# Gated cross-attention with layer norms, then expert-choice mixture-of-experts feed-forward layer

A Trainium2 kernel in raw Bass, and a series of changes to it. Each change is traced through the code, then its result is given.

The attention phase runs steps i from -1 to 16; a step projects row i + 1 (`P`), attends row i over 16 head turns (`A`) and finishes row i - 1 (`U`). The tensor engine places the fills of `FILLS` alternately in the two `W` banks. The scalar and vector engines evacuate each fill, often as a high part and a low remainder, under the counts of `filled` and `drained`. gpsimd applies most of the layer norms, and sync moves rows by DMA. An expert phase then gathers 512 tokens a pass, two passes for each of 8 experts, applies the feed-forward layer and scatter-adds the gated result; explicit semaphores order everything.

## The inputs

The reference program's inputs, by name, type and shape:

~~~text
x: float32 [16, 256, 512]
ctx_1024: float32 [16, 256, 512]
g_xattn: float32 [1]
g_ffn: float32 [1]
L0_xattn_wq_w: float32 [512, 512]
L0_xattn_wq_b: float32 [512]
L0_xattn_wk_w: float32 [512, 512]
L0_xattn_wk_b: float32 [512]
L0_xattn_wv_w: float32 [512, 512]
L0_xattn_wv_b: float32 [512]
L0_xattn_wo_w: float32 [512, 512]
L0_xattn_wo_b: float32 [512]
L0_ffn_Wr: float32 [512, 8]
L0_ffn_W1: float32 [8, 512, 2048]
L0_ffn_b1: float32 [8, 2048]
L0_ffn_W2: float32 [8, 2048, 512]
L0_ffn_b2: float32 [8, 512]
~~~

## The kernel

This version passes the check below. Parts that the changes do not touch are left out, as marked.

~~~python
from contextlib import ExitStack
import concourse.bass as bass
from concourse import mybir
ALU = mybir.AluOpType
ACT = mybir.ActivationFunctionType
AX = mybir.AxisListType.X
F32 = mybir.dt.float32
F32R = mybir.dt.float32r
BF16 = mybir.dt.bfloat16
I32 = mybir.dt.int32
U32 = mybir.dt.uint32
P = 128
BATCH, SEQ, D = 16, 256, 512
HEADS = 16
DH = D // HEADS
HPB = P // DH
KB = D // P
TPB = SEQ // P
N = BATCH * SEQ
EXPERTS = 8
TOPK = max(4, -(-N * 2 // EXPERTS))
DI = 2048
HB = DI // P
SCALE = float(DH) ** -0.5
EPS = 1e-5
MASKED = -1e30
ROW = D + EXPERTS
SLOTS = 512
PASSES = TOPK // SLOTS
STILES = SLOTS // P
CHUNKS = P // EXPERTS
CHUNK = N // CHUNKS
NS = TOPK // P
STACK = (("hi", "hi", "lo"), ("hi", "lo", "hi"))
VW = DH + 1
FILLS = [("CT0", "P", 0), ("Q2", "A", 0), ("CT1", "P", 1), ("Q3", "A", 1), ("XT0", "P", 2), ("K0", "P", 2),
         ("AT0", "U", 3), ("AT1", "U", 4), ("V0", "P", 4), ("XT1", "P", 6), ("O0", "U", 6), ("O1", "U", 8),
         ("Q0", "P", 10), ("X2T0", "U", 12), ("K1", "P", 12), ("X2T1", "U", 13), ("R", "U", 14), ("V1", "P", 14)]
LONG = ("K0", "K1", "Q0", "V0", "V1", "O0", "O1")
LATE = ("O0", "O1", "R")
BLOCKS = {"Q2": (2,), "Q3": (3,), "K0": (0, 1), "Q0": (0, 1), "K1": (2, 3)}
ORDER = [w for w, _, _ in FILLS]
LAST = BATCH
STEADY = (3, BATCH - 1)
def stages(i):
    if not isinstance(i, int):
        return "PAU"
    return "P" * (i + 1 < BATCH) + "A" * (0 <= i < BATCH) + "U" * (i >= 1)
def fills(i):
    return [(w, s, h) for w, s, h in FILLS if s in stages(i)]
def parts_at(i, n):
    if "A" not in stages(i):
        return [(w, part) for w, _, _ in fills(i) for part in ((0, 1) if w in LONG else (None,))]
    parts = []
    for w, _, at in fills(i):
        parts += [(at, w, 0), (at + 1, w, 1)] if w in LONG else [(at, w, None)]
    return [(w, part) for at, w, part in parts if at == n]
def ends_at(i, n):
    return [w for w, part in parts_at(i, n) if part != 0]
def fill(i, what):
# ... lines 61 to 63 left out
    def before(step, bank):
        return sum(sum(n % 2 == bank for n in range(len(fills(s)))) for s in range(-1, step))
# ... lines 66 to 68 left out
def of_row(what, b):
    stage = next(s for w, s, _ in FILLS if w == what)
    return fill({"P": b - 1, "A": b, "U": b + 1}[stage], what)
def block_program(nc, a, out):
    ctx = ExitStack()
    with ctx:
        def sb(name, shape, dt=F32, where=ctx):
            return where.enter_context(nc.sbuf_tensor(name, shape, dt))
        def sem(name):
            return ctx.enter_context(nc.semaphore(name))
        rows_dram = nc.dram_tensor("token_rows", [N, ROW], F32)
# ... lines 80 to 82 left out
        psum = [ctx.enter_context(nc.psum_tensor(f"bank{i}", [P, 512], F32)) for i in range(8)]
# ... lines 84 to 108 left out
def attention_phase(nc, a, out, rows_dram, ident, scores, tanh_g, psum, sb_all, sem):
    ctx = ExitStack()
    with ctx:
        def sb(name, shape, dt=F32):
            return sb_all(name, shape, dt, ctx)
# ... lines 114 to 123 left out
        S, PT, O, W = psum[0:2], psum[2:4], psum[4:6], psum[6:8]
# ... lines 125 to 130 left out
        def load_first(sp):
            sp.dma_start(xin[0][:], x_v[0]).then_inc(x_in[0], 16)
            sp.dma_start(cin[0][:], c_v[0]).then_inc(c_in[0], 16)
# ... lines 134 to 141 left out
        QT = {s: sb(f"QT_{s}", [P, KB, SEQ], F32R) for s in ("hi", "lo")}
        KT = {s: sb(f"KT_{s}", [P, KB, SEQ], F32R) for s in ("hi", "lo")}
        QS = sb("Q_stacked", [len(STACK[0]) * DH, HPB, KB, SEQ], F32R)
        KS = sb("K_stacked", [len(STACK[0]) * DH, HPB, KB, SEQ], F32R)
        V = [sb(f"V{p}", [P, TPB, HEADS, VW]) for p in range(2)]
        E = [sb(f"E{p}", [P, 3 * P]) for p in range(2)]
        ET = [sb(f"ET{p}", [P, 3 * P]) for p in range(2)]
# ... lines 149 to 179 left out
        STACKED = 16 * 2 * len(STACK[0]) * HPB
# ... lines 181 to 188 left out
        def wait(eng, semaphore, value):
            if not isinstance(value, int) or value > 0:
                eng.wait_ge(semaphore, value)
        def wait_banks(eng, semaphores, b, whats, banks=(0, 1)):
            for bank in banks:
                of_bank = [w for w in whats if of_row(w, b)[0] == bank]
                if of_bank:
                    eng.wait_ge(semaphores[bank], of_row(max(of_bank, key=ORDER.index), b)[1])
                    if eng is nc.sync:
                        eng.sem_inc(waited)
        def wait_filled(eng, b, *whats):
            wait_banks(eng, filled, b, whats)
        def wait_drained(eng, b, *whats):
            wait_banks(eng, drained, b, whats)
        def exists(b):
            return not isinstance(b, int) or b >= 0
        def at_start(i):
            return isinstance(i, int) and i == -1
        def steps(eng, step, ahead=0):
            for i in range(-1, STEADY[0]):
                step(i, i % 2, i // 2)
            first = STEADY[0]
            turns = (STEADY[1] - ahead - first) // 2
            with eng.Fori(0, turns) as j:
                for k in range(2):
                    step(2 * j + (first + k), (first + k) % 2, j + (first + k) // 2)
            for i in range(first + 2 * turns, LAST + 1):
                step(i, i % 2, i // 2)
        block = ctx.enter_context(nc.Block())
        @block.sync
        def _(sp):
            def stack(half, to, parts, order):
                fbs = slice(half * KB // 2, (half + 1) * KB // 2)
                for n, part_ in enumerate(order):
                    for j in range(HPB):
                        sp.dma_start(to[n * DH:(n + 1) * DH, j, fbs, :].bitcast(F32),
                                     parts[part_][j * DH:(j + 1) * DH, fbs, :].bitcast(F32)).then_inc(stacked[half], 16)
            def step(i, p, h):
# ... lines 227 to 233 left out
                if not isinstance(i, int) or i + 2 < BATCH:
                    wait(sp, xn_ready, TPB * (i + 1))
                    sp.sem_inc(waited)
                    sp.dma_start(xin[p][:], x_v[i + 2]).then_inc(x_in[p], 16)
                    if exists(i):
                        wait_filled(sp, i, "CT1")
                        sp.sem_inc(waited)
                    sp.dma_start(cin[p][:], c_v[i + 2]).then_inc(c_in[p], 16)
                if "A" in stages(i):
                    if exists(i - 2):
                        sp.wait_ge(x1_stored[p], 16 * h)
                        sp.sem_inc(waited)
                    sp.dma_start(x1[p][:], x_v[i]).then_inc(xres_in[p], 16)
                if "P" in stages(i):
                    if "A" in stages(i):
                        sp.wait_ge(s_done, i * HEADS + HEADS // 2)
                        sp.sem_inc(waited)
                    wait_drained(sp, i + 1, "K0")
                    sp.sem_inc(waited)
                    stack(0, KS, KT, STACK[1])
                    wait_drained(sp, i + 1, "Q0")
                    sp.sem_inc(waited)
                    stack(0, QS, QT, STACK[0])
                if "U" in stages(i):
                    q = 1 - p
                    wait_drained(sp, i - 1, "O1")
                    sp.sem_inc(waited)
                    sp.dma_start(out_v[i - 1], x1[q][:]).then_inc(x1_stored[q], 16)
                    sp.wait_ge(prob_ready, i)
                    sp.sem_inc(waited)
                    sp.dma_start(rows_v[i - 1], rows[q][:]).then_inc(rows_stored[q], 16)
            steps(sp, step, 1)
            for p in range(2):
                sp.wait_ge(x1_stored[p], 16 * (BATCH // 2))
                sp.wait_ge(rows_stored[p], 16 * (BATCH // 2))
        @block.gpsimd
        def _(pool):
            def inverse_deviation(mv, ve, rstd, ready_mv, n_mv, s_ve, n_ve, s_rstd):
                pool.wait_ge(ready_mv, n_mv)
                pool.sem_inc(waited)
                pool.tensor_scalar(ve, mv[:, :, 1], EPS, None, ALU.add).then_inc(s_ve, 1)
                pool.wait_ge(s_ve, n_ve + 1)
                pool.tensor_tensor(rstd, ve, half[:, 0:ve.shape[1]], ALU.pow).then_inc(s_rstd, 1)
                pool.wait_ge(s_rstd, n_ve + 1)
                pool.sem_inc(waited)
            def norm1(b, p):
                inverse_deviation(mv1, ve1[:], rstd1[:], ln1_mv, TPB * (b + 1), ln1_ve, b, ln1_rstd)
                if not exists(b - 1):
                    return
                if exists(b - 1):
                    wait_filled(pool, b - 1, "XT1")
                pool.sem_inc(waited)
                for t in range(TPB):
                    pool.tensor_scalar(xn[:, t, :], xin[p][:, t, :], mv1[:, t, 0:1], rstd1[:, t:t + 1],
                                       ALU.subtract, ALU.mult).then_inc(xn_ready, 1)
            def norm2(b, p, h, t):
                inverse_deviation(mv2[:, t:t + 1, :], ve2[:, t:t + 1], rstd2[:, t:t + 1], ln2_mv,
                                  TPB * b + t + 1, ln2_ve, TPB * b + t, ln2_rstd)
                if isinstance(b, int) and b == BATCH - 1:
                    return
                if t == 0 and exists(b - 2):
                    pool.wait_ge(rows_stored[p], 16 * h)
                pool.sem_inc(waited)
                pool.tensor_scalar(rows[p][:, t, 0:D], x1[p][:, t, :], mv2[:, t, 0:1], rstd2[:, t:t + 1],
                                   ALU.subtract, ALU.mult).then_inc(xn2_ready, 1)
            def step(i, p, h):
                q = 1 - p
# ... lines 301 to 304 left out
                if "U" in stages(i):
                    pool.wait_ge(xres_in[q], 16 * (hq + 1))
                    pool.tensor_tensor(x1[q][:], x1[q][:], bo[:, None, :].to_broadcast([P, TPB, D]),
                                       ALU.add).then_inc(xb_ready, 1)
                if "U" in stages(i):
                    for t in range(TPB):
# ... lines 311 to 318 left out
        def _(act):
            def exp_head(n, e):
                act.wait_ge(least_done, n + 1)
                act.activation(E[e][:, 0:P], E[e][:, 0:P], ACT.Exp, bias=least[e][:, 0:1], scale=-1.0)
                act.activation(E[e][:, P:3 * P], E[e][:, P:3 * P], ACT.Exp, bias=least[e][:, 1:2],
                               scale=-1.0).then_inc(e_done, 1)
            def evacuate(what, i, p):
                bank, n = fill(i, what)
                w = W[bank]
                b, q = i + 1, 1 - p
                two = w[:, :].rearrange("p (k s) -> p k s", k=2)
                if what in ("XT0", "XT1", "CT0", "CT1", "AT0", "AT1"):
                    k = 2 * int(what[-1])
                    to, s_hi = {"X": (xnT, x_hi), "C": (cT, c_hi), "A": (aT, a_hi)}[what[0]]
                    if what == "XT0" and exists(b - 1):
                        wait_filled(act, b - 1, "Q3")
                    if what == "CT0" and exists(b - 1):
                        wait_filled(act, b - 1, "K1", "V1")
                    if what == "AT0" and exists(i - 2):
                        wait_filled(act, i - 2, "O1")
                    act.wait_ge(filled[bank], n)
                    act.activation(to[0][:, k:k + 2, :], two, ACT.Copy).then_inc(s_hi, 1)
                if what in BLOCKS:
                    k = BLOCKS[what][0]
                    to, bias = (QT, bq) if what[0] == "Q" else (KT, bk)
                    row = i if what in ("Q2", "Q3") else b
                    wait(act, stacked[k // 2], STACKED * row)
                    act.wait_ge(filled[bank], n)
                    for f in BLOCKS[what]:
                        ins = act.activation(to["hi"][:, f, :], two[:, f - k, :], ACT.Identity, bias=bias[:, f:f + 1])
                    ins.then_inc(qk_hi, 1)
                if what in ("X2T0", "X2T1"):
                    t = int(what[-1])
                    if t == 0 and exists(i - 2):
                        wait_filled(act, i - 2, "R")
                    act.wait_ge(filled[bank], n)
                    act.activation(xn2T[:, t, :, :], w[:, :].rearrange("p (k s) -> p k s", k=KB),
                                   ACT.Copy).then_inc(drained[bank], 1)
                if what == "R":
                    bank, n = fill(i, "R")
                    act.wait_ge(drained[bank], n)
                    act.activation(rexp[:], rdiff[:], ACT.Exp).then_inc(r_exp, 1)
            def step(i, p, h):
                for n in range(HEADS if "A" in stages(i) else 1):
                    if "A" in stages(i):
                        g = i * HEADS + n
                        act.wait_ge(t_done, g + 1)
                        wait(act, pv_done, g - 1)
                        act.activation(ET[n % 2][:], PT[n % 2][:, 0:3 * P], ACT.Copy).then_inc(et_done, 1)
                        if n + 1 < HEADS or "P" in stages(i):
                            exp_head(g + 1, (n + 1) % 2)
                    for what in ends_at(i, n):
                        if what != "R" or "A" not in stages(i):
                            evacuate(what, i, p)
                    if n == HEADS - 1 and "U" in stages(i):
                        evacuate("R", i, p)
                if at_start(i):
                    exp_head(0, 0)
            steps(act, step)
        @block.vector
        def _(dve):
            def masked_scores(n, e):
# ... lines 381 to 388 left out
            def normalise_group(g, p, fb):
                o = O[fb % 2][:, 0:TPB * HPB * VW].rearrange("p (t h v) -> p t h v", t=TPB, v=VW)
                flat = O[fb % 2][:, 0:TPB * HPB * VW].rearrange("p (g v) -> p g v", v=VW)
                dve.wait_ge(pv_done, HPB * (g + 1))
                dve.reciprocal(rsum[:, :], flat[:, :, DH]).then_inc(sums_inv, 1)
                dve.wait_ge(sums_inv, g + 1)
                inv = rsum[:, :].rearrange("p (t h) -> p t h", t=TPB)[:, :, :, None].to_broadcast([P, TPB, HPB, DH])
                dve.tensor_tensor(attn[p][:, :, fb * P:(fb + 1) * P].rearrange("p t (h v) -> p t h v", v=DH),
                                  o[:, :, :, 0:DH], inv, ALU.mult).then_inc(norm_done, 1)
            def ln1(b, p, h):
                dve.wait_ge(x_in[p], 16 * (h + 1))
                wait(dve, ln1_mv, TPB * b)
                for t in range(TPB):
                    dve.bn_stats(stats1[:, t, :], xin[p][:, t, :]).then_inc(ln1_stats, 1)
                dve.wait_ge(ln1_stats, TPB * (b + 1))
                wait(dve, xn_ready, TPB * b)
                dve.sem_inc(waited)
                for t in range(TPB):
                    dve.bn_aggr(mv1[:, t, :], stats1[:, t, :]).then_inc(ln1_mv, 1)
            def evacuate(what, i, p):
                bank, n = fill(i, what.rstrip("+"))
                w = W[bank]
                b, q = i + 1, 1 - p
                two = w[:, :].rearrange("p (k s) -> p k s", k=2)
                if what in ("XT0", "XT1", "CT0", "CT1", "AT0", "AT1"):
                    f = int(what[-1])
                    k = 2 * f
                    to, s_hi = {"X": (xnT, x_hi), "C": (cT, c_hi), "A": (aT, a_hi)}[what[0]]
                    row = i - 1 if what[0] == "A" else b
                    dve.wait_ge(s_hi, 2 * row + f + 1)
                    dve.tensor_tensor(to[1][:, k:k + 2, :], two, to[0][:, k:k + 2, :].bitcast(F32),
                                      ALU.subtract).then_inc(drained[bank], 1)
                if what in BLOCKS:
                    k = BLOCKS[what][0]
                    to, bias = (QT, bq) if what[0] == "Q" else (KT, bk)
                    dve.wait_ge(qk_hi, len(BLOCKS) * (i + 1) - 2 + list(BLOCKS).index(what) + 1)
                    dve.sem_inc(waited)
                    for f in BLOCKS[what]:
                        ins = dve.scalar_tensor_tensor(out=to["lo"][:, f, :], in0=two[:, f - k, :],
                                                       scalar=bias[:, f:f + 1], in1=to["hi"][:, f, :].bitcast(F32),
                                                       op0=ALU.add, op1=ALU.subtract)
                    ins.then_inc(drained[bank], 1)
                if what in ("V0", "V1"):
                    t = int(what[-1])
                    if t == 0 and exists(b - 2):
                        dve.wait_ge(pv_done, HEADS * (b - 1))
                    dve.wait_ge(filled[bank], n)
                    dve.tensor_tensor(V[q][:, t, :, 0:DH], w[:, :].rearrange("p (h v) -> p h v", v=DH),
                                      bv[:, :].rearrange("p (h v) -> p h v", v=DH), ALU.add).then_inc(drained[bank], 1)
                if what in ("O0", "O1"):
                    t = int(what[-1])
                    dve.wait_ge(filled[bank], n)
                    dve.wait_ge(xb_ready, i)
                    dve.scalar_tensor_tensor(out=x1[q][:, t, :], in0=w[:, :], scalar=tanh_g[:, 0:1],
                                             in1=x1[q][:, t, :], op0=ALU.mult, op1=ALU.add).then_inc(drained[bank], 1)
                if what in ("O0+", "O1+"):
                    t = int(what[1])
                    dve.wait_ge(drained[bank], n)
                    wait(dve, ln2_mv, TPB * (i - 2) + t + 1)
                    dve.bn_stats(stats2[:, t, :], x1[q][:, t, :]).then_inc(ln2_stats, 1)
                    dve.wait_ge(ln2_stats, TPB * (i - 1) + t + 1)
                    wait(dve, xn2_ready, TPB * (i - 2) + t + 1)
                    dve.sem_inc(waited)
                    dve.bn_aggr(mv2[:, t, :], stats2[:, t, :]).then_inc(ln2_mv, 1)
                    if isinstance(i, int) and i == LAST:
                        dve.wait_ge(ln2_rstd, TPB * (i - 1) + t + 1)
                        dve.wait_ge(ln2_mv, TPB * (i - 1) + t + 1)
                        dve.wait_ge(rows_stored[q], 16 * ((i - 1) // 2))
                        dve.tensor_scalar(rows[q][:, t, 0:D], x1[q][:, t, :], mv2[:, t, 0:1], rstd2[:, t:t + 1],
                                          ALU.subtract, ALU.mult).then_inc(xn2_ready, 1)
                if what == "R":
                    logits = w[:, 0:TPB * EXPERTS].rearrange("p (t e) -> p t e", t=TPB)
                    dve.wait_ge(filled[bank], n)
                    dve.tensor_reduce(rmax[:], logits, AX, ALU.max).then_inc(r_max, 1)
                    dve.wait_ge(r_max, i)
                    wait(dve, r_exp, i - 1)
                    dve.tensor_tensor(rdiff[:], logits, rmax[:, :, None].to_broadcast([P, TPB, EXPERTS]),
                                      ALU.subtract).then_inc(drained[bank], 1)
            def router_end(i, p):
                q = 1 - p
                dve.wait_ge(r_exp, i)
                dve.tensor_reduce(rtot[:], rexp[:], AX, ALU.add).then_inc(r_tot, 1)
                dve.wait_ge(r_tot, i)
                dve.reciprocal(rinv[:], rtot[:]).then_inc(r_inv, 1)
                dve.wait_ge(r_inv, i)
                inv = rinv[:, :, None].to_broadcast([P, TPB, EXPERTS])
                wait(dve, score_kept, i - 1)
                dve.tensor_tensor(prob[:], rexp[:], inv, ALU.mult)
                dve.tensor_tensor(rows[q][:, :, D:ROW], rexp[:], inv, ALU.mult).then_inc(prob_ready, 1)
            def step(i, p, h):
                if at_start(i):
                    for p2 in range(2):
                        dve.memset(V[p2][:, :, :, DH:VW], 1.0).then_inc(ones_set, 1)
                if at_start(i):
                    ln1(0, 0, 0)
                    dve.wait_ge(ln1_rstd, 1)
                    dve.wait_ge(ln1_mv, TPB)
                    for t in range(TPB):
                        dve.tensor_scalar(xn[:, t, :], xin[0][:, t, :], mv1[:, t, 0:1], rstd1[:, t:t + 1],
                                          ALU.subtract, ALU.mult).then_inc(xn_ready, 1)
                for n in range(HEADS if "A" in stages(i) else 1):
                    if "A" in stages(i):
                        g = i * HEADS + n
                        if n + 1 < HEADS or "P" in stages(i):
                            masked_scores(g + 1, (n + 1) % 2)
                        if n % HPB == 1 and n > 1:
                            normalise_group(i * KB + n // HPB - 1, p, n // HPB - 1)
                    if "U" in stages(i) and n == (1 if "A" in stages(i) else 0):
                        normalise_group(i * KB - 1, 1 - p, KB - 1)
                    if "A" in stages(i):
                        for what in ends_at(i, n - 1):
                            if what in LATE:
                                evacuate(what, i, p)
                        for what in ends_at(i, n - 2):
                            if what in ("O0", "O1"):
                                evacuate(what + "+", i, p)
                        for what in ends_at(i, n):
                            if what not in LATE and n < HEADS - 1:
                                evacuate(what, i, p)
                    if n == 7 and not (isinstance(i, int) and i + 2 >= BATCH):
                        ln1(i + 2, p, h + 1)
                    if n == HEADS - 1 or "A" not in stages(i):
                        for what in ends_at(i, n):
                            if what == "V1" and "A" in stages(i) and "U" in stages(i):
                                router_end(i, p)
                            evacuate(what, i, p)
                            if what in ("O0", "O1"):
                                evacuate(what + "+", i, p)
                        if "U" in stages(i) and not ("A" in stages(i) and "P" in stages(i)):
                            router_end(i, p)
                if at_start(i):
                    ln1(1, 1, 0)
# ... lines 521 to 523 left out
        def _(pe):
            def scores_of(i, p, n):
                fb, j = divmod(n, HPB)
                g = i * HEADS + n
                if n % (HEADS // 2) == 0:
                    pe.wait_ge(stacked[n // (HEADS // 2)], STACKED * (i + 1))
                wait(pe, least_done, g - 1)
                s = S[n % 2]
# ... lines 532 to 534 left out
            def turn(i, n):
                g = i * HEADS + n
                pe.wait_ge(e_done, g + 1)
                wait(pe, et_done, g - 1)
                for k in range(3):
                    ins = pe.transpose(PT[n % 2][:, k * P:(k + 1) * P], E[n % 2][:, k * P:(k + 1) * P], ident[:])
                ins.then_inc(t_done, 1)
            def values_of(i, p, n):
                fb, j = divmod(n, HPB)
                g = i * HEADS + n
                if n == 0:
                    wait_drained(pe, i, "V0", "V1")
                    if isinstance(i, int) and i == 0:
                        pe.wait_ge(ones_set, 2)
# ... lines 549 to 556 left out
                pe.matmul(o[:, at1:at1 + VW], et[:, 2 * P:3 * P], v[:, 1, n, :], start=False,
                          stop=True).then_inc(pv_done, 1)
            def products(to, pairs, part):
                n = 3 * len(pairs)
                terms = [(x, y) for (lh, ll), (rh, rl) in pairs for x, y in ((lh, rh), (lh, rl), (ll, rh))]
                which = range(n) if part is None else range(part * n // 2, (part + 1) * n // 2)
                for at in which:
                    ins = pe.matmul(to, *terms[at], start=(at == 0), stop=(at == n - 1))
                return ins
            def filling(what, part, i, p):
# ... lines 567 to 571 left out
                if what in ("XT0", "XT1", "CT0", "CT1", "AT0", "AT1"):
                    k0 = 2 * int(what[-1])
                    if what[0] == "X":
                        src = xn
                        pe.wait_ge(xn_ready, TPB * (b + 1))
                    elif what[0] == "C":
                        src = cin[q]
                        pe.wait_ge(c_in[q], 16 * (hrow(b, q)))
                    else:
                        src = attn[q]
                        pe.wait_ge(norm_done, KB * i)
                    for k in range(2):
                        for t in range(TPB):
                            ins = pe.transpose(w[:, (k * TPB + t) * P:(k * TPB + t + 1) * P],
                                               src[:, t, (k0 + k) * P:(k0 + k + 1) * P], ident[:])
                if what in BLOCKS:
                    if what == "Q0" and not part:
                        wait_banks(pe, drained, b, ("XT0", "XT1"), (1 - bank,))
                    if what == "K0" and not part:
                        wait_banks(pe, drained, b, ("CT0", "CT1"), (1 - bank,))
                    k = BLOCKS[what][0]
                    name, src = ("wq", xnT) if what[0] == "Q" else ("wk", cT)
                    for f in BLOCKS[what] if part is None else (k + part,):
                        cols = slice(f * P, (f + 1) * P)
                        ins = products(w[:, (f - k) * SEQ:(f - k + 1) * SEQ],
                                       [((w_hi[name][:, c, cols], w_lo[name][:, c, cols]),
                                         (src[0][:, c, :], src[1][:, c, :])) for c in range(KB)], None)
                if what in ("V0", "V1", "O0", "O1"):
                    if what == "O0" and not part:
                        wait_banks(pe, drained, i - 1, ("AT0", "AT1"), (1 - bank,))
                    if what == "V0" and not part:
                        wait_banks(pe, drained, b, ("CT0", "CT1"), (1 - bank,))
                    t = int(what[-1])
                    cols = slice(t * P, (t + 1) * P)
# ... lines 606 to 608 left out
                if what in ("X2T0", "X2T1"):
                    t = int(what[-1])
                    pe.wait_ge(xn2_ready, TPB * (i - 1) + t + 1)
                    for k in range(KB):
                        ins = pe.transpose(w[:, k * P:(k + 1) * P], rows[q][:, t, k * P:(k + 1) * P], ident[:])
# ... lines 614 to 622 left out
            def hrow(b, q):
                return halves_of["h"] + 1
# ... lines 625 to 642 left out
def weights_setup(nc, a, const_ready, ident, mask, half, bq, bk, bv, bo, wr, tanh_g, w_hi, w_lo, names, W, load_first,
                  sem):
    ctx = ExitStack()
    with ctx:
        raw = {n: ctx.enter_context(nc.sbuf_tensor(n + "_raw", [P, KB, D], F32)) for n in names}
        gates = ctx.enter_context(nc.sbuf_tensor("gates", [P, 2], F32))
        bo_raw = ctx.enter_context(nc.sbuf_tensor("bo_raw", [P, D], F32))
# ... lines 650 to 656 left out
        def _(sp):
            for n in names:
                src = a[f"L0_xattn_{n}_w"].rearrange("(f p) d -> p f d", p=P)
                for f in range(KB):
                    sp.dma_start(raw[n][:, f], src[:, f]).then_inc(w_in[n], 16)
            load_first(sp)
# ... lines 663 to 696 left out
        def _(dve):
            for n, name in enumerate(names):
                for k in range(KB):
                    f = n * KB + k
                    dve.wait_ge(w_hi_done, f + 1)
                    dve.tensor_tensor(w_lo[name][:, k, :], W[f % len(W)][:, :], w_hi[name][:, k, :].bitcast(F32),
                                      ALU.subtract).then_inc(w_lo_done, 1)
# ... lines 704 to 715 left out
def load_block(sp, a, raw1, raw2, w_in, e, m):
    w1 = a["L0_ffn_W1"].rearrange("e (k p) (m h) -> e m p k h", p=P, h=P)
    w2 = a["L0_ffn_W2"].rearrange("e (m p) d -> e m p d", p=P)
    sp.dma_start(raw1[m % 2][:], w1[e, m]).then_inc(w_in[m % 2], 16)
    sp.dma_start(raw2[m % 2][:], w2[e, m]).then_inc(w_in[m % 2], 16)
def selection_phase(nc, a, ident, scores, ring, raw1, raw2, w_in, index, b1, numbers, psum, sem):
    ctx = ExitStack()
    TOP_BIT = 29
    part, iota, tile_no, lane = numbers
    with ctx:
        def sb(name, shape, dt=F32):
            return ctx.enter_context(nc.sbuf_tensor(name, shape, dt))
# ... lines 728 to 774 left out
        def _(act):
            for m in range(HB):
                act.wait_ge(w_in[m % 2], 32 * (m // 2 + 1))
                act.activation(ring["w1_hi"][:, m], raw1[m % 2][:], ACT.Copy)
                act.activation(ring["w2_hi"][:, m], raw2[m % 2][:], ACT.Copy).then_inc(w_hi_done, 1)
# ... lines 780 to 831 left out
            def then(ins):
                done[0] += 1
                ins.then_inc(step_done, 1)
                dve.wait_ge(step_done, done[0])
# ... lines 836 to 893 left out
def expert_phase(nc, a, out, rows_dram, ident, tanh_g, ring, raw1, raw2, w_in, index, b1, numbers, psum, sb_all, sem):
    ctx = ExitStack()
    part, iota, tile_no, lane = numbers
    PIECES = 8
    TILES = N // P // PIECES
    LAST_E = EXPERTS - 1
    TURN_AT = 9
    with ctx:
        def sb(name, shape, dt=F32):
            return sb_all(name, shape, dt, ctx)
# ... lines 904 to 911 left out
        b2 = sb("b2", [P, D])
        part_now = sb("part_now", [P, 2, TPB, BATCH], BF16)
        column = sb("column", [P, TPB, BATCH, NS], BF16)
        token = sb("token", [P, TPB, BATCH, NS, 2], BF16)
        slot = [sb(f"slot{n}", [P, TILES, P], BF16) for n in range(2)]
        found = sb("found", [P, NS, 2])
        H, XB, Y = psum[0:2], psum[2:4], psum[4:8]
        picked = sem("picked")
        xg_in = sem("xg_in")
        x_turned, x_hi, x_ready = sem("x_turned"), sem("xg_hi"), sem("x_ready")
        gate_ready = sem("gate_set")
        h_filled, h_hi_done = sem("h_filled"), sem("h_hi_done")
        h_full = sem("h_full")
        h_ready = sem("h_ready")
        y_step = sem("y_step")
        y_free = [sem(f"y_free{n}") for n in range(2)]
        y_out = sem("y_out")
        y_landed = sem("y_landed")
        y_clear = sem("y_clear")
        w_hi_done = sem("w_hi_next")
        w_ready = sem("w_ready")
        b2_in = sem("b2_in")
        part_cut, column_set, token_set = sem("part_cut"), sem("column_set"), sem("token_set")
        slot_set = sem("slot_set")
        slot_used = sem("slot_used")
        found_out, index_set = sem("found_out"), sem("index_set")
        passed = sem("passed")
        block = ctx.enter_context(nc.Block())
        out_rows = out.rearrange("b s d -> (b s) d")
        def experts(eng, expert):
            with eng.Fori(0, LAST_E) as e:
                expert(e, False)
            expert(LAST_E, True)
        @block.sync
        def _(sp):
            sp.dma_start(b2[:], a["L0_ffn_b2"][0].partition_broadcast(P)).then_inc(b2_in, 16)
            def expert(e, last):
                if last:
                    return
                for m in range(HB):
# ... lines 952 to 954 left out
                    load_block(sp, a, raw1, raw2, w_in, e + 1, m)
                sp.wait_ge(y_out, STILES * PASSES * (e + 1))
                sp.sem_inc(passed)
                sp.dma_start(b2[:], a["L0_ffn_b2"][e + 1].partition_broadcast(P)).then_inc(b2_in, 16)
                sp.wait_ge(w_ready, HB * (e + 2))
                sp.sem_inc(passed)
            experts(sp, expert)
        @block.gpsimd
        def _(pool):
            pool.sem_inc(y_clear)
            def gather(e, u, half_):
                tiles = slice(half_ * STILES, (half_ + 1) * STILES)
                pool.tensor_copy(picks[half_][:, None, :], index[:, bass.ds(e, 1), tiles]).then_inc(picked, 1)
                pool.wait_ge(picked, u + 1)
                pool.wait_ge(x_turned, KB * u)
                pool.wait_ge(gate_ready, u)
                pool.sem_inc(passed)
                for t in range(STILES):
                    pool.indirect_dma_start(
                        out=xg[:, t, :], out_offset=None, in_=rows_dram[:, :],
                        in_offset=bass.IndirectOffsetOnAxis(ap=picks[half_][:, t:t + 1], axis=0)).then_inc(xg_in, 16)
            pool.tensor_copy(picks[0][:, None, :], index[:, 0:1, 0:STILES]).then_inc(picked, 1)
            pool.wait_ge(picked, 1)
            for t in range(STILES):
# ... lines 979 to 981 left out
            def expert(e, last):
                for half_ in range(PASSES):
                    u = PASSES * e + half_
                    if half_ + 1 < PASSES:
                        gather(e, u + 1, half_ + 1)
                    elif not last:
                        pool.wait_ge(index_set, e + 1)
                        gather(e + 1, u + 1, 0)
                    for t in range(STILES):
                        pool.wait_ge(y_out, STILES * u + t + 1)
                        pool.sem_inc(passed)
                        pool.indirect_dma_start(
                            out=out_rows, out_offset=bass.IndirectOffsetOnAxis(ap=picks[half_][:, t:t + 1], axis=0),
                            in_=y[:, t, :], in_offset=None, compute_op=ALU.add).then_inc(y_landed, 16)
                    pool.wait_ge(y_landed, 16 * STILES * (u + 1))
                    pool.sem_inc(y_clear)
            experts(pool, expert)
        @block.scalar
        def _(act):
            act.sem_inc(h_full, 2)
            act.sem_inc(y_free[1], STILES // 2)
            def x_high(f, u2, k):
                act.wait_ge(x_turned, f + 1)
                act.activation(xT[u2][0][:, k, :], XB[k % 2][:, :], ACT.Copy).then_inc(x_hi, 1)
            def w_high(e, m, s):
                act.wait_ge(w_in[m % 2], 32 * (HB // 2) * (e + 1) + 32 * (m // 2 + 1))
                act.wait_ge(y_step, s + 3)
                act.activation(ring["w1_hi"][:, m], raw1[m % 2][:], ACT.Copy)
                act.activation(ring["w2_hi"][:, m], raw2[m % 2][:], ACT.Copy).then_inc(w_hi_done, 1)
            def hidden(e, s, m):
                act.wait_ge(h_filled, s + 1)
                act.wait_ge(h_ready, s + 1)
                act.sem_inc(passed)
                act.activation(h[m % 2][:], H[m % 2][:, :], ACT.Gelu, bias=b1[:, bass.ds(e, 1), m]).then_inc(h_full, 1)
                act.wait_ge(h_full, s + 3)
                act.wait_ge(y_step, s + 1)
# ... lines 1018 to 1020 left out
            hidden(0, 0, 0)
            def expert(e, last):
                for half_ in range(PASSES):
                    u = PASSES * e + half_
                    end = last and half_ == PASSES - 1
                    for m in range(HB):
# ... lines 1027 to 1029 left out
                        if m == HB - 1:
                            act.wait_ge(gate_ready, u + 1)
                            act.wait_ge(y_step, HB * (u + 1) + 2)
                            act.wait_ge(y_clear, u + 1)
# ... lines 1034 to 1043 left out
        def _(dve):
# ... lines 1045 to 1047 left out
            def gates_of(e, u, u2):
                dve.wait_ge(xg_in, 16 * STILES * (u + 1))
                if not isinstance(u, int) or u >= 2:
                    dve.wait_ge(y_clear, u)
                dve.tensor_scalar(gate[u2][:, :, None], xg[:, :, bass.ds(e + D, 1)], tanh_g[:, 1:2], None,
                                  ALU.mult).then_inc(gate_ready, 1)
            def x_low(f, u2, k):
                dve.wait_ge(x_hi, f + 1)
                dve.tensor_tensor(xT[u2][1][:, k, :], XB[k % 2][:, :], xT[u2][0][:, k, :].bitcast(F32),
                                  ALU.subtract).then_inc(x_ready, 1)
            def w_low(e, m):
                dve.wait_ge(w_hi_done, HB * e + m + 1)
                dve.tensor_tensor(ring["w1_lo"][:, m], raw1[m % 2][:], ring["w1_hi"][:, m].bitcast(F32), ALU.subtract)
                dve.tensor_tensor(ring["w2_lo"][:, m], raw2[m % 2][:], ring["w2_hi"][:, m].bitcast(F32),
                                  ALU.subtract).then_inc(w_ready, 1)
            def hidden(s, m):
                dve.wait_ge(h_hi_done, s + 1)
                dve.tensor_tensor(h_lo[m % 2][:], h[m % 2][:], h_hi[m % 2][:].bitcast(F32),
                                  ALU.subtract).then_inc(h_ready, 1)
            def find_tokens(e, n):
                if n == 0:
                    dve.tensor_copy(part_now[:], part[:, :, :, bass.ds((e + 1) * CHUNKS, CHUNKS)]).then_inc(part_cut, 1)
                    dve.wait_ge(part_cut, e + 1)
                    dve.sem_inc(passed)
                    token_numbers(dve, column, token, part_now[:, 1], numbers, column_set, e + 1, (token_set, passed))
                t, c = divmod(n * TILES, BATCH)
                shape = [P, TILES, P]
                dve.wait_ge(slot_used, PIECES * e + n + 1)
                dve.sem_inc(passed)
                dve.tensor_tensor(slot[n % 2][:], iota[:, None, :].to_broadcast(shape),
                                  part_now[:, 0, t, c:c + TILES, None].to_broadcast(shape),
                                  ALU.is_equal).then_inc(slot_set, 1)
            def found_tokens(e):
# ... lines 1081 to 1085 left out
                dve.scalar_tensor_tensor(out=index[:, bass.ds(e + 1, 1), :], in0=found[:, None, :, 0], scalar=float(P),
                                         in1=found[:, None, :, 1], op0=ALU.mult, op1=ALU.add).then_inc(index_set, 1)
            gates_of(0, 0, 0)
            for k in range(KB):
                x_low(k, 0, k)
            hidden(0, 0)
            def expert(e, last):
                for half_ in range(PASSES):
                    u = PASSES * e + half_
                    end = last and half_ == PASSES - 1
                    for m in range(HB):
# ... lines 1097 to 1099 left out
                        if m == HB - 1:
                            dve.wait_ge(y_step, HB * (u + 1) + 2)
                            dve.wait_ge(y_clear, u + 1)
                            dve.sem_inc(passed)
                            for t in range(0, STILES, 2):
                                dve.tensor_scalar(y[:, t, :], Y[t][:, :], gate[half_][:, t:t + 1], None,
                                                  ALU.mult).then_inc(y_free[0], 1)
                            dve.wait_ge(b2_in, 16 * (e + 1))
                            for t in range(STILES):
                                dve.wait_ge(y_free[t % 2], STILES // 2 * (u + 1) + t // 2 + 1)
                                dve.sem_inc(passed)
                                dve.scalar_tensor_tensor(out=y[:, t, :], in0=b2[:], scalar=gate[half_][:, t:t + 1],
                                                         in1=y[:, t, :], op0=ALU.mult, op1=ALU.add).then_inc(y_out, 1)
                        if half_ == 0 and not last and m < PIECES:
                            find_tokens(e, m)
                        if half_ == 0 and not last and m == PIECES:
                            found_tokens(e)
                        if half_ == PASSES - 1 and not last:
                            w_low(e, m)
# ... lines 1119 to 1125 left out
        def _(pe):
            pe.sem_inc(y_step, 2)
            pe.sem_inc(slot_used, 2)
            def turn_tokens(f, u, k):
                if k == 0:
                    pe.wait_ge(xg_in, 16 * STILES * (u + 1))
                if not isinstance(f, int) or f >= 2:
                    pe.wait_ge(x_ready, f - 1)
# ... lines 1134 to 1193 left out
_OUT = (BATCH, SEQ, D)
def kernel(**inputs):
# ... lines 1196 to 1200 left out
    args = {n: nc.dram_tensor(f"in_{n}", arrays[f"in_{n}"].shape, mybir.dt.from_np(arrays[f"in_{n}"].dtype),
                              kind="ExternalInput").ap() for n in inputs}
    out = nc.dram_tensor("out_x", _OUT, F32, kind="ExternalOutput").ap()
# ... lines 1204 to 1207 left out
~~~

## The check

Each version is built for the chip and then run in the instruction-level simulator with its race detector on. The run must end, and the outputs must be finite and agree with the reference within bounds. A version can fail by a data race (a PSUM bank conflict among them), a semaphore race, a deadlock, NaN or inf, wrong values, a read of memory that it has not written, or a refusal by the build. The simulator fills memory that was never written with NaN and refuses most reads of bytes that still belong to an earlier tile.

## Change 1, to the kernel above

This one passes the check and is taken as given; a later change starts from it.

~~~diff
--- before.py
+++ after.py
@@ -34,10 +34,10 @@
 STACK = (("hi", "hi", "lo"), ("hi", "lo", "hi"))
 VW = DH + 1
 FILLS = [("CT0", "P", 0), ("Q2", "A", 0), ("CT1", "P", 1), ("Q3", "A", 1), ("XT0", "P", 2), ("K0", "P", 2),
-         ("AT0", "U", 3), ("AT1", "U", 4), ("V0", "P", 4), ("XT1", "P", 6), ("O0", "U", 6), ("O1", "U", 8),
+         ("AT0", "U", 3), ("AT1", "U", 4), ("V0", "P", 4), ("XT1", "P", 5), ("O0", "U", 6), ("O1", "U", 8),
          ("Q0", "P", 10), ("X2T0", "U", 12), ("K1", "P", 12), ("X2T1", "U", 13), ("R", "U", 14), ("V1", "P", 14)]
 LONG = ("K0", "K1", "Q0", "V0", "V1", "O0", "O1")
-LATE = ("O0", "O1", "R")
+SHORT = ("CT0", "CT1", "XT0", "XT1", "AT0", "AT1", "Q2", "Q3")
 BLOCKS = {"Q2": (2,), "Q3": (3,), "K0": (0, 1), "Q0": (0, 1), "K1": (2, 3)}
 ORDER = [w for w, _, _ in FILLS]
 LAST = BATCH
@@ -278,8 +278,6 @@
                 pool.sem_inc(waited)
             def norm1(b, p):
                 inverse_deviation(mv1, ve1[:], rstd1[:], ln1_mv, TPB * (b + 1), ln1_ve, b, ln1_rstd)
-                if not exists(b - 1):
-                    return
                 if exists(b - 1):
                     wait_filled(pool, b - 1, "XT1")
                 pool.sem_inc(waited)
@@ -289,8 +287,6 @@
             def norm2(b, p, h, t):
                 inverse_deviation(mv2[:, t:t + 1, :], ve2[:, t:t + 1], rstd2[:, t:t + 1], ln2_mv,
                                   TPB * b + t + 1, ln2_ve, TPB * b + t, ln2_rstd)
-                if isinstance(b, int) and b == BATCH - 1:
-                    return
                 if t == 0 and exists(b - 2):
                     pool.wait_ge(rows_stored[p], 16 * h)
                 pool.sem_inc(waited)
@@ -450,12 +446,6 @@
                     wait(dve, xn2_ready, TPB * (i - 2) + t + 1)
                     dve.sem_inc(waited)
                     dve.bn_aggr(mv2[:, t, :], stats2[:, t, :]).then_inc(ln2_mv, 1)
-                    if isinstance(i, int) and i == LAST:
-                        dve.wait_ge(ln2_rstd, TPB * (i - 1) + t + 1)
-                        dve.wait_ge(ln2_mv, TPB * (i - 1) + t + 1)
-                        dve.wait_ge(rows_stored[q], 16 * ((i - 1) // 2))
-                        dve.tensor_scalar(rows[q][:, t, 0:D], x1[q][:, t, :], mv2[:, t, 0:1], rstd2[:, t:t + 1],
-                                          ALU.subtract, ALU.mult).then_inc(xn2_ready, 1)
                 if what == "R":
                     logits = w[:, 0:TPB * EXPERTS].rearrange("p (t e) -> p t e", t=TPB)
                     dve.wait_ge(filled[bank], n)
@@ -481,11 +471,6 @@
                         dve.memset(V[p2][:, :, :, DH:VW], 1.0).then_inc(ones_set, 1)
                 if at_start(i):
                     ln1(0, 0, 0)
-                    dve.wait_ge(ln1_rstd, 1)
-                    dve.wait_ge(ln1_mv, TPB)
-                    for t in range(TPB):
-                        dve.tensor_scalar(xn[:, t, :], xin[0][:, t, :], mv1[:, t, 0:1], rstd1[:, t:t + 1],
-                                          ALU.subtract, ALU.mult).then_inc(xn_ready, 1)
                 for n in range(HEADS if "A" in stages(i) else 1):
                     if "A" in stages(i):
                         g = i * HEADS + n
@@ -496,14 +481,14 @@
                     if "U" in stages(i) and n == (1 if "A" in stages(i) else 0):
                         normalise_group(i * KB - 1, 1 - p, KB - 1)
                     if "A" in stages(i):
-                        for what in ends_at(i, n - 1):
-                            if what in LATE:
+                        for what in ends_at(i, n - 1)[-1:]:
+                            if what not in SHORT:
                                 evacuate(what, i, p)
                         for what in ends_at(i, n - 2):
                             if what in ("O0", "O1"):
                                 evacuate(what + "+", i, p)
                         for what in ends_at(i, n):
-                            if what not in LATE and n < HEADS - 1:
+                            if what in SHORT or what != ends_at(i, n)[-1]:
                                 evacuate(what, i, p)
                     if n == 7 and not (isinstance(i, int) and i + 2 >= BATCH):
                         ln1(i + 2, p, h + 1)
@@ -511,7 +496,8 @@
                         for what in ends_at(i, n):
                             if what == "V1" and "A" in stages(i) and "U" in stages(i):
                                 router_end(i, p)
-                            evacuate(what, i, p)
+                            if what == ends_at(i, n)[-1] or "A" not in stages(i):
+                                evacuate(what, i, p)
                             if what in ("O0", "O1"):
                                 evacuate(what + "+", i, p)
                         if "U" in stages(i) and not ("A" in stages(i) and "P" in stages(i)):
@@ -915,6 +901,7 @@
         token = sb("token", [P, TPB, BATCH, NS, 2], BF16)
         slot = [sb(f"slot{n}", [P, TILES, P], BF16) for n in range(2)]
         found = sb("found", [P, NS, 2])
+        gated_b2 = sb("gated_b2", [P, D])
         H, XB, Y = psum[0:2], psum[2:4], psum[4:8]
         picked = sem("picked")
         xg_in = sem("xg_in")
@@ -930,7 +917,7 @@
         y_clear = sem("y_clear")
         w_hi_done = sem("w_hi_next")
         w_ready = sem("w_ready")
-        b2_in = sem("b2_in")
+        b2_in, b2_gated = sem("b2_in"), sem("b2_gated")
         part_cut, column_set, token_set = sem("part_cut"), sem("column_set"), sem("token_set")
         slot_set = sem("slot_set")
         slot_used = sem("slot_used")
~~~

## Change 2, to the kernel above

~~~diff
--- before.py
+++ after.py
@@ -278,8 +278,6 @@
                 pool.sem_inc(waited)
             def norm1(b, p):
                 inverse_deviation(mv1, ve1[:], rstd1[:], ln1_mv, TPB * (b + 1), ln1_ve, b, ln1_rstd)
-                if not exists(b - 1):
-                    return
                 if exists(b - 1):
                     wait_filled(pool, b - 1, "XT1")
                 pool.sem_inc(waited)
@@ -289,8 +287,6 @@
             def norm2(b, p, h, t):
                 inverse_deviation(mv2[:, t:t + 1, :], ve2[:, t:t + 1], rstd2[:, t:t + 1], ln2_mv,
                                   TPB * b + t + 1, ln2_ve, TPB * b + t, ln2_rstd)
-                if isinstance(b, int) and b == BATCH - 1:
-                    return
                 if t == 0 and exists(b - 2):
                     pool.wait_ge(rows_stored[p], 16 * h)
                 pool.sem_inc(waited)
~~~

The two early returns in norm1 and norm2 are removed, so gpsimd also normalises the first batch row into xn and the last into rows, while the vector code stays as it was. Two things are to be checked: whether all writes of xn for row 0 are ordered and xn_ready counts TPB per row, and whether the same holds for the last rows buffer and xn2_ready.

`norm1(0)` starts with `inverse_deviation`, which waits for `ln1_mv` at 2 and raises `ln1_rstd` to 1. `exists(b - 1)` is false for `b` = 0, so gpsimd now goes straight to its `pool.tensor_scalar(xn[:, t, :], ...`. Under `at_start(i)` the vector engine passes `dve.wait_ge(ln1_rstd, 1)` and writes the same `xn[:, t, :]`. One increment releases both, and neither waits for the other: gpsimd has seen the vector engine only up to its second `bn_aggr`. The two writes of `xn[:, 0, :]` are unordered. `xn_ready` also gets 4 increments for row 0. `ln1(1, 1, 0)`, which waits for 2, can then overwrite `mv1` while gpsimd still reads it.

The last row holds a second fault of the same kind. `norm2` for row 15 and the block under `i == LAST` both write `rows[1][:, t, 0:D]`, and `xn2_ready` ends at 34 where 32 is counted. That belongs to step 16. The clash on `xn` falls in the start-up step, so the kernel breaks there first, with a data race.

Verdict: it fails with a data race.

Result: the version failed with a data race.

~~~text
RaceCondition: Single-core race (core 0)
WRITE(xn) without proper synchronization with prior op WRITE(xn) which is DVE instruction #23, but this WRITE is only synchronized with DVE instructions through #22.
Prior Instruction I-2292 : DVE TensorScalarPtr wait:S[ln1_mv]>=2 out=[dt.float32@xn_set:[[1024, 128], [1, 512]]] in=[dt.float32@xin0_set:[[1024, 128], [1, 512]], dt.float32@mv1_set:[[4, 128], [1, 1]], dt.float32@rstd1_set:[[2, 128], [1, 1]]] op0=AluOpType.subtract reverse0=False op1=AluOpType.mult reverse1=False apply_transpose=False is_tensor_scalar_addr=False is_scalar_tensor_tensor=False is_tensor_tensor_scan=False negate_second_output=False  update:S[xn_ready]++1
[cut]
~~~

## Change 3, to the kernel above

~~~diff
--- before.py
+++ after.py
@@ -345,8 +345,8 @@
                     wait(act, stacked[k // 2], STACKED * row)
                     act.wait_ge(filled[bank], n)
                     for f in BLOCKS[what]:
-                        ins = act.activation(to["hi"][:, f, :], two[:, f - k, :], ACT.Identity, bias=bias[:, f:f + 1])
-                    ins.then_inc(qk_hi, 1)
+                        act.activation(to["hi"][:, f, :], two[:, f - k, :], ACT.Identity,
+                                       bias=bias[:, f:f + 1]).then_inc(qk_hi, 1)
                 if what in ("X2T0", "X2T1"):
                     t = int(what[-1])
                     if t == 0 and exists(i - 2):
~~~

The scalar engine's Q and K evacuation now increments qk_hi after every activation of a block instead of once after the block's last one. Two things are to be checked: whether the vector engine's qk_hi threshold, built from len(BLOCKS), matches the increments made per step, and whether each scalar_tensor_tensor starts only after all activations of its own block have finished with to["hi"] and the W bank.

`BLOCKS` has 5 names but 8 columns: one each for `Q2` and `Q3`, two each for `K0`, `Q0` and `K1`. The vector threshold `len(BLOCKS) * (i + 1) - 2 + list(BLOCKS).index(what) + 1` allows one increment per name. In step -1 only `K0`, `Q0` and `K1` run, with thresholds 1, 2 and 3, while the scalar engine now makes 6 increments. The counts disagree.

`K0` is the first block met. It is the fourth fill of step -1, after `CT0`, `CT1` and `XT0`, so it lies in `W[1]`, which is `psum[7]`. The activation for `f` = 0 completes and lifts `qk_hi` to 1. That meets the vector wait, and `scalar_tensor_tensor` for `f` = 0 may read the bank while the activation for `f` = 1 is still reading its other 256 columns. No line orders these two reads. The Trainium skill's PSUM page counts two engines reading one bank and quadrant together as a collision, disjoint columns included, with wrong data returned. The kernel fails with a data race on that bank.

Verdict: it fails with a data race.

Result: the version failed with a data race.

~~~text
PsumBankConflict: PSUM bank conflict (core 0): DVE READ(bank7) and the earlier Activation READ(bank7) both use PSUM bank 7, partitions 0-31, and nothing orders them: the earlier instruction is Activation instruction #22 and engine DVE is only synchronized with Activation instructions through #21. Two engines may not access one 2048-byte PSUM bank within the same 32-partition quadrant at the same time, reads included and whether or not their bytes overlap (here partitions 0-127 on Activation and 0-127 on DVE): the bank is one single-ported RAM per partition and the hardware does not arbitrate. On trn2 the NEFF runs to completion and NRT reports TRAINIUM_NC_ERROR_TYPE_PSUM_COLLISION (NRT_EXEC_COMPLETED_WITH_ERR, code 1004), a colliding read can return corrupted data and a colliding Activation or DVE write is mostly dropped; measured for every pairing of a PE write, an Activation read or write and a DVE read or write in one block, clean across quadrants and across banks. Order the two with a semaphore wait, or put them on different banks. (neuron-cc's scheduler fences such pairs, in a pass concourse does not run; Tile serializes the accesses to each PSUM bank.)
[cut]
~~~

## Change 4, on top of change 1

~~~diff
--- before.py
+++ after.py
@@ -974,7 +974,18 @@
                     elif not last:
                         pool.wait_ge(index_set, e + 1)
                         gather(e + 1, u + 1, 0)
+                    pool.wait_ge(b2_in, 16 * (e + 1))
+                    pool.wait_ge(gate_ready, u + 1)
+                    pool.sem_inc(passed)
                     for t in range(STILES):
+                        if t >= 1:
+                            pool.wait_ge(y_out, STILES * u + t)
+                            pool.sem_inc(passed)
+                        pool.tensor_scalar(gated_b2[:], b2[:], gate[half_][:, t:t + 1], None,
+                                           ALU.mult).then_inc(b2_gated, 1)
+                        pool.wait_ge(b2_gated, STILES * u + t + 1)
+                        pool.wait_ge(y_free[t % 2], STILES // 2 * (u + 1) + t // 2 + 1)
+                        pool.tensor_tensor(y[:, t, :], y[:, t, :], gated_b2[:], ALU.add).then_inc(y_out, 1)
                         pool.wait_ge(y_out, STILES * u + t + 1)
                         pool.sem_inc(passed)
                         pool.indirect_dma_start(
@@ -1091,12 +1102,6 @@
                             for t in range(0, STILES, 2):
                                 dve.tensor_scalar(y[:, t, :], Y[t][:, :], gate[half_][:, t:t + 1], None,
                                                   ALU.mult).then_inc(y_free[0], 1)
-                            dve.wait_ge(b2_in, 16 * (e + 1))
-                            for t in range(STILES):
-                                dve.wait_ge(y_free[t % 2], STILES // 2 * (u + 1) + t // 2 + 1)
-                                dve.sem_inc(passed)
-                                dve.scalar_tensor_tensor(out=y[:, t, :], in0=b2[:], scalar=gate[half_][:, t:t + 1],
-                                                         in1=y[:, t, :], op0=ALU.mult, op1=ALU.add).then_inc(y_out, 1)
                         if half_ == 0 and not last and m < PIECES:
                             find_tokens(e, m)
                         if half_ == 0 and not last and m == PIECES:
~~~

The gated b2 addition to y moves from the vector engine to gpsimd, which multiplies b2 by gate into gated_b2 and adds that before each scatter. Two things are to be checked: whether the y_free waits cover the write of each y tile before gpsimd adds to it, and whether b2, gate and gated_b2 are each overwritten only after gpsimd's reads of them have finished.

The vector engine still writes `y[:, t, :]` for `t` = 0 and 2, adding 1 to `y_free[0]` each time; odd tiles are signalled by `y_free[1]`. gpsimd's add waits at `STILES // 2 * (u + 1) + t // 2 + 1`, the threshold the vector loop had, which rises by 2 per pass as the increments do. The next pass cannot count early: its writes wait for `y_clear` at u + 2, raised only once this pass's scatters have landed. Each add follows its tile's write.

Sync reloads `b2` after `y_out` reaches 8 * (e + 1). Every `y_out` increment comes from an add issued behind the `b2_gated` wait of its tile, so all eight reads of `b2` are over. `gates_of` for pass u waits for `y_clear` at u; one increment is initial, so pass u - 2, the buffer's last user, has landed. `gated_b2` is rewritten for tile `t` after `pool.wait_ge(y_out, STILES * u + t)`, when the previous add is complete; for `t` = 0 the wait before the preceding pass's last scatter does this. All three are safe.

Verdict: it passes the check.

Result: the version passed the check.

## Change 5, to the kernel above

~~~diff
--- before.py
+++ after.py
@@ -289,8 +289,6 @@
             def norm2(b, p, h, t):
                 inverse_deviation(mv2[:, t:t + 1, :], ve2[:, t:t + 1], rstd2[:, t:t + 1], ln2_mv,
                                   TPB * b + t + 1, ln2_ve, TPB * b + t, ln2_rstd)
-                if isinstance(b, int) and b == BATCH - 1:
-                    return
                 if t == 0 and exists(b - 2):
                     pool.wait_ge(rows_stored[p], 16 * h)
                 pool.sem_inc(waited)
@@ -450,12 +448,6 @@
                     wait(dve, xn2_ready, TPB * (i - 2) + t + 1)
                     dve.sem_inc(waited)
                     dve.bn_aggr(mv2[:, t, :], stats2[:, t, :]).then_inc(ln2_mv, 1)
-                    if isinstance(i, int) and i == LAST:
-                        dve.wait_ge(ln2_rstd, TPB * (i - 1) + t + 1)
-                        dve.wait_ge(ln2_mv, TPB * (i - 1) + t + 1)
-                        dve.wait_ge(rows_stored[q], 16 * ((i - 1) // 2))
-                        dve.tensor_scalar(rows[q][:, t, 0:D], x1[q][:, t, :], mv2[:, t, 0:1], rstd2[:, t:t + 1],
-                                          ALU.subtract, ALU.mult).then_inc(xn2_ready, 1)
                 if what == "R":
                     logits = w[:, 0:TPB * EXPERTS].rearrange("p (t e) -> p t e", t=TPB)
                     dve.wait_ge(filled[bank], n)
~~~

The last batch row's normalisation into rows moves from the vector engine to gpsimd by removing the early return in norm2 and the vector block guarded by i == LAST. Two things are to be checked: whether xn2_ready still reaches the counts that the last X2T0 and X2T1 transposes wait for, and whether the rows_stored wait at t == 0 protects both halves of the reused rows buffer.

In step 16 the `X2T0` and `X2T1` transposes wait for `xn2_ready` at `TPB * (i - 1) + t + 1`, 31 and 32. Rows 0 to 14 supply 30. `norm2` was already entered for both tiles of row 15: the removed vector lines waited on `ln2_rstd`, which only its `inverse_deviation` raises. Without the return it continues to one `pool.tensor_scalar` per tile, adding the 31st and 32nd increments. `inverse_deviation` has by then waited for `ln2_mv` and its own `ln2_rstd`, so both statistics are complete. On the vector side `O0+` and `O1+` wait for `xn2_ready` only at 29 and 30, so nothing waits in a circle.

Row 15 uses `rows[1]`, stored before by rows 1, 3, 5, 7, 9, 11 and 13, which makes 7 * 16 = 112. At `t` = 0 gpsimd waits for `rows_stored[p]` at `16 * h` with h = 15 // 2 = 7, the store of row 13. That single DMA reads the whole `rows[q][:]`, both tiles. The `t` = 1 write stands behind the same wait in gpsimd's program, so both halves are protected.

Verdict: it passes the check.

Result: the version passed the check.

## Change 6, on top of change 4

~~~diff
--- before.py
+++ after.py
@@ -287,6 +287,8 @@
             def norm2(b, p, h, t):
                 inverse_deviation(mv2[:, t:t + 1, :], ve2[:, t:t + 1], rstd2[:, t:t + 1], ln2_mv,
                                   TPB * b + t + 1, ln2_ve, TPB * b + t, ln2_rstd)
+                if isinstance(b, int) and b == BATCH - 1:
+                    return
                 if t == 0 and exists(b - 2):
                     pool.wait_ge(rows_stored[p], 16 * h)
                 pool.sem_inc(waited)
@@ -446,6 +448,12 @@
                     wait(dve, xn2_ready, TPB * (i - 2) + t + 1)
                     dve.sem_inc(waited)
                     dve.bn_aggr(mv2[:, t, :], stats2[:, t, :]).then_inc(ln2_mv, 1)
+                    if isinstance(i, int) and i == LAST:
+                        dve.wait_ge(ln2_rstd, TPB * (i - 1) + t + 1)
+                        dve.wait_ge(ln2_mv, TPB * (i - 1) + t + 1)
+                        dve.wait_ge(rows_stored[q], 16 * ((i - 1) // 2))
+                        dve.tensor_scalar(rows[q][:, t, 0:D], x1[q][:, t, :], mv2[:, t, 0:1], rstd2[:, t:t + 1],
+                                          ALU.subtract, ALU.mult).then_inc(xn2_ready, 1)
                 if what == "R":
                     logits = w[:, 0:TPB * EXPERTS].rearrange("p (t e) -> p t e", t=TPB)
                     dve.wait_ge(filled[bank], n)
~~~

The last batch row's normalisation into rows moves from gpsimd to the vector engine, through an early return in norm2 and a vector block guarded by i == LAST. Two things are to be checked: whether the ln2_rstd and rows_stored waits cover the read of rstd2 and the reuse of rows[q], and whether xn2_ready gets exactly one increment per tile of that row.

In step 16, `q` is 1. gpsimd's `norm2` for row 15 still runs `inverse_deviation` before the new return. It waits for `ln2_mv` at 31 + t, raised by the `bn_aggr` just above the new block, and its `pow` into `rstd2[:, t:t + 1]` raises `ln2_rstd` to 31 + t. The vector engine waits for that value at `TPB * (i - 1) + t + 1`, so it reads a finished `rstd2`, and gpsimd needs nothing further from it. `rows[1]` held rows 1, 3, 5, 7, 9, 11 and 13, seven stores; `16 * ((i - 1) // 2)` is 112, the last of them.

`xn2_ready` is 30 before this row: the vector engine has evacuated `R` of step 15, which the tensor engine fills after `X2T1`, itself waiting for 30. The return takes gpsimd's two increments away, and the new `dve.tensor_scalar` gives one per tile, 31 and 32, the counts that `X2T0` and `X2T1` await. `steps` runs `i` = 16 in its unrolled tail, so both `isinstance` guards hold and name the same row.

Verdict: it passes the check.

Result: the version passed the check.
